# A change to a kernel

A Trainium2 kernel in raw Bass. Each change is traced through the code before it is run; then its result is given, and at the end why.

## The inputs

From the reference program:

~~~python
kernel_name = 'mk_gnn_preln_d4_gnn_r16_9cd523'
~~~

The reference program's inputs, by name, type and shape:

~~~text
x: float32 [625, 512]
src: int32 [20000]
dst: int32 [20000]
edge_weight: float32 [20000]
node_vec1: float32 [625, 1]
L0_gnn_W_conv: float32 [512, 128]
L0_gnn_b_conv: float32 [128]
L0_gnn_W_lin: float32 [128, 512]
L0_gnn_b_lin: float32 [512]
L1_gnn_W_l: float32 [512, 512]
L1_gnn_W_r: float32 [512, 512]
L1_gnn_b: float32 [512]
L2_gnn_f_w1: float32 [64, 16]
L2_gnn_f_b1: float32 [16]
L2_gnn_f_w2: float32 [16, 16]
L2_gnn_f_b2: float32 [16]
L2_gnn_s1_w: float32 [4, 16, 512]
L2_gnn_s1_b: float32 [4, 512]
L2_gnn_b1_w: float32 [4, 16, 512]
L2_gnn_b1_b: float32 [4, 512]
L2_gnn_wq: float32 [4, 512, 512]
L2_gnn_bq: float32 [4, 512]
L2_gnn_wk: float32 [4, 512, 512]
L2_gnn_bk: float32 [4, 512]
L2_gnn_wv: float32 [4, 512, 512]
L2_gnn_bv: float32 [4, 512]
L2_gnn_wo: float32 [4, 512, 512]
L2_gnn_bo: float32 [4, 512]
L2_gnn_s2_w: float32 [4, 16, 512]
L2_gnn_s2_b: float32 [4, 512]
L2_gnn_b2_w: float32 [4, 16, 512]
L2_gnn_b2_b: float32 [4, 512]
L2_gnn_m_w1: float32 [4, 512, 512]
L2_gnn_m_b1: float32 [4, 512]
L2_gnn_m_w2: float32 [4, 512, 512]
L2_gnn_m_b2: float32 [4, 512]
L3_gnn_W_f: float32 [512, 4, 64]
L3_gnn_att_src_f: float32 [4, 64]
L3_gnn_att_dst_f: float32 [4, 64]
L3_gnn_bias_f: float32 [256]
L3_gnn_W_b: float32 [512, 4, 64]
L3_gnn_att_src_b: float32 [4, 64]
L3_gnn_att_dst_b: float32 [4, 64]
L3_gnn_bias_b: float32 [256]
L3_gnn_W_fuse: float32 [512, 512]
L3_gnn_b_fuse: float32 [512]
L3_gnn_bn_gamma: float32 [512]
L3_gnn_bn_beta: float32 [512]
~~~

## The kernel

This version passes the check below. Parts that the changes do not touch are left out, as marked.

~~~python
from contextlib import ExitStack
import numpy as np
import concourse.bass as bass
from concourse import mybir
F32 = mybir.dt.float32
F32R = mybir.dt.float32r
BF16 = mybir.dt.bfloat16
F16 = mybir.dt.float16
I32 = mybir.dt.int32
ALU = mybir.AluOpType
ACT = mybir.ActivationFunctionType
AX = mybir.AxisListType
P = 128
N = 625
NT = (N + P - 1) // P
NP = NT * P
TAIL = N - (NT - 1) * P
HALF = NP // 2
D = 512
KT = D // P
E = 20000
GROUP = 512
CH = GROUP // P
NG = (E + GROUP - 1) // GROUP
ELAST = E - (NG - 1) * GROUP
WIN = 40
PASS_MUL = 2 ** 16 // WIN + 1
assert all((i * PASS_MUL) >> 16 == i // WIN for i in range(NP + 1))
HOT = 4
assert NG % HOT == 0 and NT * 2 * WIN <= 512
ACCW = NP + WIN
BLOCKS = 4
HEADS = 4
DH = D // HEADS
L3H = 4
L3C = D // (2 * L3H)
NJ = 2 * L3H
NF = 32
C16 = 16
EPS = 1e-5
NOEDGE = -1e30
RING = 6
STAGE = 2
LAG = 3
PRE_BIG = ["src", "w", "base", "dst"] + [f"l0_{t}" for t in range(NT)] + ["z1", "cond", "hall"]
MID_BIG = ["degw", "degc", "agg"] + [f"l1_{t}" for t in range(NT)]
def norm_order(ln):
    return [f"c{ln}_0", f"c{ln}_1", f"t{ln}_0", f"c{ln}_2", f"t{ln}_1", f"c{ln}_3", f"t{ln}_2",
            f"c{ln}_4", f"t{ln}_3", f"t{ln}_4"]
def attention_order(scores_first):
    steps = []
    for k in range(HEADS * NT + LAG):
        scores = [("S", k)] if k < HEADS * NT else []
        kk = k - LAG
        turned = [("PV", kk // NT - 1)] if kk >= NT and kk % NT == 0 else []
        turned += [("T", kk)] if kk >= 0 else []
        steps += scores + turned if scores_first else turned + scores
    return steps + [("PV", HEADS - 1)]
ATT = attention_order(True)
ATT_ACT = attention_order(False)
IN_HEADS = (4, 6, 8, 10)
BLOCK_BIG = (norm_order(0) + [f"q{h}" for h in range(HEADS)] + [f"k{h}" for h in range(HEADS)]
             + [f"v{t}" for t in range(NT)] + [f"{a}{b}" for a, b in ATT] + norm_order(1)
             + [f"m{o}" for o in range(KT)])
L3_BIG = ([f"l3_{t}" for t in range(NT)] + [f"mt{t}" for t in range(NT)] + ["as"]
          + [f"am{j}" for j in range(NJ)] + ["vt"]
          + ["vb0"] + sum([[f"vb{j + 1}", f"va{j}"] if j < NJ - 1 else [f"va{j}"] for j in range(NJ)], [])
          + [f"f{o}" for o in range(KT)])
PRE_ROW = ["vec", "brow"] + [f"o{t}" for t in range(NT)]
MID_ROW = [f"z{t}" for t in range(NT)] + sum([[f"r{t}", f"a{t}"] for t in range(NT)], [])
BLOCK_ROW = [f"wo{t}" for t in range(NT)] + [f"m2_{t}" for t in range(NT)]
L3_ROW = [f"H{t}" for t in range(NT)] + sum([[f"P{j}a", f"P{j}b"] for j in range(NJ)], []) + [f"y{t}" for t in range(NT)]
NBIG, NROW = 3, 2
NE = 4
assert PRE_BIG.index("hall") == len(PRE_BIG) - 1 and PRE_BIG.index("hall") % NBIG == 2
BIG0 = {n: i for i, n in enumerate(PRE_BIG + MID_BIG)}
BIGB = len(BIG0)
BIGBLK = {n: BIGB + i for i, n in enumerate(BLOCK_BIG)}
BIG3 = {n: BIGB + BLOCKS * len(BLOCK_BIG) + i for i, n in enumerate(L3_BIG)}
ROW0 = {n: i for i, n in enumerate(PRE_ROW + MID_ROW)}
ROWB = len(ROW0)
ROWBLK = {n: ROWB + i for i, n in enumerate(BLOCK_ROW)}
ROW3 = {n: ROWB + BLOCKS * len(BLOCK_ROW) + i for i, n in enumerate(L3_ROW)}
assert len(BLOCK_BIG) % NBIG == 0 and len(BLOCK_ROW) % NROW == 0
Q_CONV, Q_LIN, Q_L, Q_R = 0, 1, 2, 2 + KT
RING_BLK = 2 + 2 * KT
PERBLK = 6 * KT
F_LOADS = 3 + 2 * 4
VECS = 3 * BLOCKS * KT + 4 * KT + 1
RING_L3 = RING_BLK + BLOCKS * PERBLK
S_COND = RING_BLK
S_BLK = S_COND + 4
S_PERBLK = PERBLK + 4
# ... lines 94 to 98 left out
XN_L3 = LN_BLK + BLOCKS * 2 * NT
def wide(ap640):
    return ap640.rearrange("p (h n) -> p h n", h=2)
def build(nc, a, out):
    ctx = ExitStack()
    with ctx:
        def sb(name, shape, dt):
            return ctx.enter_context(nc.sbuf_tensor(name, shape, dt))
        def sem(name):
            return ctx.enter_context(nc.semaphore(name))
        x = sb("x", [P, NT, D], F32)
        z = sb("z", [P, NT, D], F32)
        arena1 = sb("arena1", [P, 2 * 2 * HEADS * NP], F32R)
# ... lines 112 to 116 left out
        raw = sb("raw", [P, STAGE, D], F32)
# ... lines 118 to 120 left out
        xn = sb("xn", [P, 2, D], F32)
        ident = sb("ident", [P, P], F32)
# ... lines 123 to 152 left out
        l3s = edge_col[:, 0:5 * NT * NJ].rearrange(
            "p (i t j) -> p i t j", i=5, t=NT)
# ... lines 155 to 183 left out
        sg = z[:, 0:2, :]
        maskT = acc[:, 0:NT * NP].rearrange("p (t n) -> p t n", t=NT)
        ebuf = [xn[:, :, :].rearrange("p b n -> p (b n)")[:, 0:NP]] + [
            hot_dst[:, :, :, :].rearrange("p b j n -> p (b j n)").bitcast(F32)[:, i * NP:(i + 1) * NP] for i in range(2)] + [
            raw[:, :, :].rearrange("p b n -> p (b n)")[:, 0:NP]]
        vbrow = [bias[:, :, :].rearrange("p b n -> p (b n)")[:, i * NP:(i + 1) * NP] for i in range(2)]
        l3d = [b[:, :, :].rearrange("p b n -> p (b n)")[:, NP:NP + HALF] for b in (raw, xn)]
        l3rows = arena1[0:2 * NJ, 0:2 * NP].rearrange("p (s n) -> p s n", s=2)
        l3pick = arena1[0:2 * NJ, 2 * NP:2 * NP + 2 * NJ]
        Hx = acc[:, NT * NP:NT * NP + NT * NJ // 2 * 3 * L3C].rearrange("p (t k c) -> p t k c", t=NT, k=NJ // 2)
        fT = z[:, :, :].rearrange("p t n -> p (t n)").rearrange("p (k n) -> p k n", k=KT)
        comb = fT
        combT = yT
        psum = ctx.enter_context(nc.psum_tensor("psum", [P, 2 * NBIG + NROW, D], F32))
        big = [psum[:, 2 * i:2 * i + 2, :] for i in range(NBIG)]
        row = [psum[:, 2 * NBIG + i, :] for i in range(NROW)]
        rows_wide = psum[:, 2 * NBIG:2 * NBIG + 2, 0:HALF]
        def bwide(u):
            return big[u % NBIG][:, :, 0:HALF]
        def bflat(u):
            return big[u % NBIG][:, :, :].rearrange("p h n -> p (h n)")[:, 0:NP]
        def scat(b):
            return big[b // 2][:, b % 2, 0:NT * 2 * WIN]
        def brow(u):
            return row[u % NROW][:, :]
        big_full = sem("big_full")
        big_read = sem("big_read")
        row_full = sem("row_full")
        row_read = sem("row_read")
# ... lines 213 to 283 left out
        l3hi_up = sem("l3hi_up")
# ... lines 285 to 288 left out
        am_up = sem("am_up")
        v_up = sem("v_up")
        e_up = sem("e_up")
        em_up = sem("em_up")
        p_up = sem("p_up")
        p_used = sem("p_used")
        l3d_up = sem("l3d_up")
        comb_lo_up = sem("comb_lo_up")
        comb_hi_up = sem("comb_hi_up")
        bn_up = sem("bn_up")
        bn_eps_up = sem("bn_eps_up")
        bn_rstd_up = sem("bn_rstd_up")
        sh_up = sem("sh_up")
        fn_up = sem("fn_up")
        stored = sem("stored")
        def ld_count(n):
            dmas = {S_COND + i: 5 for i in range(4)}
            for b in range(BLOCKS):
                dmas |= {S_BLK + b * S_PERBLK + PERBLK + i: 5 for i in range(4)}
            return sum(16 * dmas.get(i, 1) for i in range(n % STAGE, n + 1, STAGE))
        LD_PERBLK = ld_count(S_BLK + S_PERBLK) - ld_count(S_BLK)
        def ringpart(m):
            return ringw[:, m % RING, 0, :], ringw[:, m % RING, 1, :]
        def wait_apart(eng, semaphore, value):
            eng.wait_ge(semaphore, value)
            if not isinstance(value, int):
                eng.nop(nofuse=True)
        block = ctx.enter_context(nc.Block())
        def item_used(eng, n):
            j, st = divmod(n, NT)
            if st < NT - 1:
                eng.wait_ge(p_used, j * (NT - 1) + st + 1)
            else:
                eng.wait_ge(row_full, ROW3[f"P{j}b"] + 1)
        def pool_l3(g, rstd_of, rest):
            def item(i):
                rest(S_L3 + i, ringpart(RING_L3 + i))
# ... lines 326 to 328 left out
            item(3)
            g.wait_ge(row_full, ROWB + BLOCKS * len(BLOCK_ROW))
            for t in range(NT):
                g.tensor_scalar(mask[:, t, :], mask[:, t, :], DH ** -0.5, flag[:, 3, t:t + 1], ALU.mult, ALU.add).then_inc(m3_up, 1)
            g.memset(Hx[:, :, :, L3C:2 * L3C], 1.0).then_inc(one_up, 1)
            for i in range(KT):
                item(KT + i)
            for n in range(NJ * NT):
                j, st = divmod(n, NT)
                if st < NT - 1:
                    g.wait_ge(e_up, j * (NT - 1) + st + 1)
                else:
                    g.wait_ge(big_read, BIG3[f"va{j}"] + 1)
                m = mask[:, st, :] if j < L3H else maskT[:, st, :]
                g.tensor_tensor(ebuf[n % NE], ebuf[n % NE], m, ALU.add).then_inc(em_up, 1)
            for o in range(KT):
                g.wait_ge(bn_up, 3 * o + 3)
# ... lines 346 to 348 left out
        def act_l3(act, high, turned_relu):
            def item(i):
                high(S_L3 + i, ringpart(RING_L3 + i)[0])
            act.wait_ge(row_read, ROWB + BLOCKS * len(BLOCK_ROW))
            for i, n in enumerate(("L3_gnn_att_src_", "L3_gnn_att_dst_")):
                for d in range(2):
                    act.dma_start(bias[:, i, d * L3H * L3C:(d + 1) * L3H * L3C],
                                  a[n + "fb"[d]].rearrange("h c -> (h c)").partition_broadcast(P)).then_inc(bias_ld, 16)
            act.activation(l3pick, ident[0:2 * NJ, 0:2 * NJ], ACT.Copy).then_inc(l3hi_up, 1)
            for t in range(NT):
                if t < 4:
                    item(2 + t)
                turned_relu(BIG3[f"l3_{t}"], 0, t)
            for t in range(NT):
                act.wait_ge(row_full, ROW3[f"H{t}"] + 1)
                act.activation(Hx[:, t, :, :].rearrange("p k (s c) -> p k s c", s=3)[:, :, 0:3:2, :],
                               brow(ROW3[f"H{t}"]).rearrange("p (k s c) -> p k s c", k=NJ // 2, s=2), ACT.Copy).then_inc(hx_up, 1)
            act.wait_ge(big_read, BIG3["mt0"])
            for t in range(NT):
                act.wait_ge(big_full, BIG3[f"mt{t}"] + 1)
                act.activation(maskT[:, t, :], bflat(BIG3[f"mt{t}"]), ACT.Copy).then_inc(big_read, 1)
            item(6)
            item(7)
            for name, rows in (("as", NJ), ("vt", 2 * NJ)):
                act.wait_ge(big_full, BIG3[name] + 1)
                act.activation(l3rows[0:rows, 0, :], bflat(BIG3[name])[0:rows, :], ACT.Copy).then_inc(l3hi_up, 1)
            act.wait_ge(as_up, 2)
            def comb_high(k):
                act.wait_ge(row_read, ROW3[f"P{2 * k + 1}b"] + 1)
                act.activation(combT[:, 0, k, :], comb[:, k, :], ACT.Identity, bias=l3col[:, 0, k:k + 1]).then_inc(comb_hi_up, 1)
            for n in range(NJ * NT):
                j, st = divmod(n, NT)
                act.wait_ge(em_up, n + 1)
                act.activation(ebuf[n % NE], ebuf[n % NE], ACT.Exp, bias=l3s[:, 4, st, j:j + 1]).then_inc(p_up, 1)
                if st == NT - 2 and j % 2 == 0 and j:
                    comb_high(j // 2 - 1)
            comb_high(KT - 1)
            for o in range(KT):
                act.wait_ge(sh_up, 3 * o + 3)
                act.activation(fT[:, o, :], fT[:, o, :], ACT.Relu, bias=bnc[:, 3, o:o + 1], scale=bnc[:, 2, o:o + 1]).then_inc(fn_up, 1)
        def pe_l3(pe, turn_norm):
            for t in range(NT):
                turn_norm(BIG3[f"l3_{t}"], XN_L3 + t, t)
            pe.wait_ge(split_done, S_L3 + KT)
            for t in range(NT):
                u = ROW3[f"H{t}"]
                free_row(pe, u)
                pe.wait_ge(big_read, BIG3[f"l3_{t}"] + 1)
                w = L3H * L3C
                for d in range(2):
                    def weight(k):
                        return [r[:, (k % 2) * w:(k % 2 + 1) * w] for r in ringpart(RING_L3 + 2 * d + k // 2)]
                    ins = row_mm(pe, brow(u)[:, d * w:(d + 1) * w], sum([parts(tile_of(yT, k, t), weight(k)) for k in range(KT)], []))
                ins.then_inc(row_full, 1)
            pe.wait_ge(m3_up, NT)
            for t in range(NT):
# ... lines 405 to 416 left out
            def spread(u, i, n):
                free_big(pe, u)
                pick = l3pick[0:n, i:i + 1].broadcast_to([n, P])
                wide_mm(pe, u, [(pick, l3rows[0:n, part, :]) for part in range(2)]).then_inc(big_full, 1)
            for j in range(NJ):
                spread(BIG3[f"am{j}"], j, NJ)
            u = BIG3["vt"]
            free_big(pe, u)
            pe.wait_ge(v_up, 2)
            for t in range(NT):
                ins = pe.transpose(bflat(u)[0:2 * NJ, t * P:(t + 1) * P], l3v[:, t, :], ident[:, :])
            ins.then_inc(big_full, 1)
            pe.wait_ge(big_read, u + 1)
            pe.wait_ge(one_up, 1)
            spread(BIG3["vb0"], NJ, 2 * NJ)
            spread(BIG3["vb1"], NJ + 1, 2 * NJ)
            spread(BIG3["va0"], 0, 2 * NJ)
            for n in range(NJ * NT):
                j, st = divmod(n, NT)
                if st == 0:
                    if j + 2 < NJ:
                        spread(BIG3[f"vb{j + 2}"], NJ + j + 2, 2 * NJ)
                    if j + 1 < NJ:
                        spread(BIG3[f"va{j + 1}"], j + 1, 2 * NJ)
                    free_row(pe, ROW3[f"P{j}b"])
                pe.wait_ge(p_up, n + 1)
                lhs = Hx[:, st, j // 2, (j % 2) * L3C:(j % 2 + 2) * L3C]
                for h in range(2):
                    ins = pe.matmul(rows_wide[:, h, :], lhs, ebuf[n % NE][:, h * HALF:(h + 1) * HALF], start=(st == 0), stop=(st == NT - 1))
                ins.then_inc(*((p_used, 1) if st < NT - 1 else (row_full, 2)))
            for o in range(KT):
                u = BIG3[f"f{o}"]
                free_big(pe, u)
                pe.wait_ge(comb_lo_up, KT)
                pe.wait_ge(split_done, S_L3 + KT + o + 1)
                wide_mm(pe, u, sum([parts(wcol(RING_L3 + KT + o, k), both(combT, k)) for k in range(KT)], [])).then_inc(big_full, 1)
            pe.wait_ge(fn_up, KT)
            for t in range(NT):
                u = ROW3[f"y{t}"]
                free_row(pe, u)
                for o in range(KT):
                    ins = pe.transpose(brow(u)[:, o * P:(o + 1) * P], fT[:, o, t * P:(t + 1) * P], ident[:, :])
                ins.then_inc(row_full, 1)
        def dve_l3(dve, tile_stats, relu_norm, step):
            f32 = lambda ap: ap.bitcast(F32)
# ... lines 462 to 466 left out
            for t in range(NT):
# ... lines 468 to 471 left out
                for i in range(2):
                    dve.tensor_tensor(ebuf[i][:, 0:D], brow(u), bias[:, i, :], ALU.mult).then_inc(*((row_read, 1) if i else (prod_up, 1)))
                dve.wait_ge(prod_up, t + 1)
                dve.wait_ge(row_read, u + 1)
                for i in range(2):
                    dve.tensor_reduce(l3s[:, i, t, :], ebuf[i][:, 0:D].rearrange("p (j c) -> p j c", j=NJ), AX.X, ALU.add).then_inc(att_up, 1)
            dve.wait_ge(att_up, 2 * NT)
            dve.tensor_scalar(l3s[:, 3, :, :], l3s[:, 0, :, :], 0.8, None, ALU.mult).then_inc(as_up, 1)
            dve.tensor_scalar(l3s[:, 4, :, :], l3s[:, 0, :, :], 0.2, None, ALU.mult).then_inc(as_up, 1)
            def rows_rest(name, rows, nth):
                u = BIG3[name]
                dve.wait_ge(big_read, u)
                dve.wait_ge(l3hi_up, nth)
                dve.tensor_tensor(l3rows[0:rows, 1, :], bflat(u)[0:rows, :], f32(l3rows[0:rows, 0, :]), ALU.subtract).then_inc(big_read, 1)
            rows_rest("as", NJ, 2)
            dve.wait_ge(m3_up, NT)
            for j in range(NJ):
                u = BIG3[f"am{j}"]
                dve.wait_ge(big_full, u + 1)
                if j:
                    dve.wait_ge(big_read, u)
                for t in range(NT):
# ... lines 494 to 496 left out
                    ins = dve.tensor_tensor_reduce(wide(ebuf[t % 3]), bwide(u), wide(m), 1.0, -3e38, ALU.add, ALU.max, l3s[:, 2, t, j:j + 1])
                    ins.then_inc(*((am_up, 1) if t < NT - 1 else (big_read, 1)))
            dve.wait_ge(big_read, BIG3[f"am{NJ - 1}"] + 1)
            step(dve.tensor_tensor(l3s[:, 2, :, :], l3s[:, 2, :, :], l3s[:, 1, :, :], ALU.add))
            step(dve.scalar_tensor_tensor(l3s[:, 2, :, :], l3s[:, 2, :, :], 0.2, l3s[:, 2, :, :], ALU.mult, ALU.max))
            dve.tensor_tensor(l3v[:, :, 0:NJ], l3s[:, 1, :, :], l3s[:, 2, :, :], ALU.subtract).then_inc(v_up, 1)
            dve.scalar_tensor_tensor(l3v[:, :, NJ:2 * NJ], l3s[:, 1, :, :], 0.2, l3s[:, 2, :, :], ALU.mult, ALU.subtract).then_inc(v_up, 1)
            rows_rest("vt", 2 * NJ, 3)
            dve.wait_ge(split_done, S_L3 + 2 * KT)
            def combine(j):
                mine, other = [slice(i * L3C, (i + 1) * L3C) for i in (j % 2, 1 - j % 2)]
                dve.wait_ge(row_full, ROW3[f"P{j}b"] + 1)
                if j:
                    dve.wait_ge(row_read, ROW3[f"P{j - 1}b"] + 1)
                for h in range(2):
                    dve.tensor_scalar(l3d[h][mine], rows_wide[other, h, :], 1e-16, None, ALU.add).then_inc(l3d_up, 1)
                for h in range(2):
                    dve.wait_ge(l3d_up, 4 * j + h + 1)
                    dve.reciprocal(l3d[h][mine], l3d[h][mine]).then_inc(l3d_up, 1)
                for h in range(2):
                    dve.wait_ge(l3d_up, 4 * j + h + 3)
                    dve.tensor_tensor(comb[mine, j // 2, h * HALF:(h + 1) * HALF], rows_wide[mine, h, :], l3d[h][mine], ALU.mult).then_inc(row_read, 1)
            def comb_rest(k):
                dve.wait_ge(comb_hi_up, k + 1)
                dve.scalar_tensor_tensor(combT[:, 1, k, :], comb[:, k, :], l3col[:, 0, k:k + 1], f32(combT[:, 0, k, :]),
                                         ALU.add, ALU.subtract).then_inc(comb_lo_up, 1)
            def second_branch(j):
                u = BIG3[f"vb{j}"]
                dve.wait_ge(big_full, u + 1)
                if j >= 2:
                    dve.wait_ge(big_read, BIG3[f"va{j - 2}"] + 1)
                dve.tensor_copy(wide(vbrow[j % 2]), bwide(u)).then_inc(big_read, 1)
            second_branch(0)
            for n in range(NJ * NT):
                j, st = divmod(n, NT)
                u = BIG3[f"va{j}"]
                if st == 0:
                    if j < NJ - 1:
                        second_branch(j + 1)
                    dve.wait_ge(big_full, u + 1)
                    dve.wait_ge(big_read, BIG3[f"vb{j}"] + 1)
                if n >= NE:
                    item_used(dve, n - NE)
                ins = dve.scalar_tensor_tensor(wide(ebuf[n % NE]), bwide(u), l3s[:, 3, st, j:j + 1], wide(vbrow[j % 2]), ALU.add, ALU.max)
                ins.then_inc(*((e_up, 1) if st < NT - 1 else (big_read, 1)))
                if j and st == 2:
                    combine(j - 1)
                if st == NT - 1 and j % 2 == 0 and j:
                    comb_rest(j // 2 - 1)
            combine(NJ - 1)
            comb_rest(KT - 1)
            for o in range(KT):
                u = BIG3[f"f{o}"]
                dve.wait_ge(big_full, u + 1)
                dve.tensor_scalar(wide(fT[:, o, :]), bwide(u), l3col[:, 1, o:o + 1], None, ALU.add).then_inc(big_read, 1)
                dve.wait_ge(big_read, u + 1)
                for i, (lo, hi) in enumerate(((0, HALF), (HALF, N))):
                    dve.bn_stats(bn3[:, o, i, :], fT[:, o, lo:hi]).then_inc(bn_up, 1)
                dve.wait_ge(bn_up, 3 * o + 2)
                dve.bn_aggr(mv3[:, o, :], bn3[:, o, :, :]).then_inc(bn_up, 1)
# ... lines 557 to 563 left out
            for t in range(NT):
                u = ROW3[f"y{t}"]
                dve.wait_ge(row_full, u + 1)
                dve.tensor_tensor(x[:, t, :], x[:, t, :], brow(u), ALU.add).then_inc(row_read, 1)
        def finish(sp):
            for t in range(NT):
                sp.wait_ge(row_read, ROW3[f"y{t}"] + 1)
                rows = TAIL if t == NT - 1 else P
                sp.dma_start(out[t * P:t * P + rows, :], x[0:rows, t, :]).then_inc(stored, 16)
            sp.wait_ge(stored, 16 * NT)
        @block.sync
        def _(sp):
# ... lines 576 to 587 left out
            def stage(n, src, it=0):
                if n >= STAGE:
                    sp.wait_ge(split_done, n - STAGE + 1 + it * S_PERBLK)
                to = raw[:, n % STAGE, :]
                if len(src.shape) == 3:
                    to = to.rearrange("p (k c) -> p k c", k=src.shape[1])
                sp.dma_start(to, src).then_inc(raw_ld[n % STAGE], 16)
            def stage_cond(n, w, b, it=0):
                sp.wait_ge(split_done, n - STAGE + 1 + it * S_PERBLK)
                for i in range(4):
                    sp.dma_start(raw[32 * i:32 * i + C16, n % STAGE, :], w).then_inc(raw_ld[n % STAGE], 16)
                sp.dma_start(raw[C16:P:32, n % STAGE, :], b.unsqueeze(0).broadcast_to([4, D])).then_inc(raw_ld[n % STAGE], 16)
            def columns(w, h):
                return w[:, h * P:(h + 1) * P].rearrange("(k p) c -> p k c", p=P)
# ... lines 602 to 647 left out
                def rests(q, first, last):
                    for i in range(first, last):
                        rest(S_BLK + q + i, ringpart(RING_BLK + q + i), it)
                def add_bias(ln, t, b):
                    g.wait_ge(xn_up, LN_BLK + it * 2 * NT + ln * NT + t + 1)
                    g.tensor_tensor(z[:, t, :], z[:, t, :], bias[:, b, :], ALU.add).then_inc(xb_up, 1)
# ... lines 654 to 688 left out
        def _(g):
            own = [0]
            def step(ins):
                own[0] += 1
                ins.then_inc(gstep, 1)
                g.wait_ge(gstep, own[0])
# ... lines 695 to 699 left out
            g.iota(iota16[:, :], [[1, NP]], base=0, channel_multiplier=0,
                   allow_small_or_imprecise_dtypes=True).then_inc(const0, 1)
            step(g.memset(fcol[:, :], 0.0))
            g.iota(fcol[0:NF, 0:1].bitcast(I32), [[1, 1]], base=1, channel_multiplier=1).then_inc(const1, 1)
# ... lines 704 to 717 left out
            def rstd_of(i, slot):
                wait_apart(g, aggr_up, i + 1)
                g.tensor_scalar(veps[:, slot:slot + 1], mv[:, slot, 1:2], EPS, 1.0, ALU.add, ALU.mult).then_inc(eps_up, 1)
                g.wait_ge(eps_up, i + 1)
                g.tensor_tensor(rstd[:, slot:slot + 1], veps[:, slot:slot + 1], half[:, 0:1], ALU.pow).then_inc(rstd_up, 1)
            def rest(n, to, it=0):
                g.wait_ge(shi_up, n + 1 + it * S_PERBLK)
                g.tensor_tensor(to[1], raw[:, n % STAGE, :], to[0].bitcast(F32), ALU.subtract).then_inc(split_done, 1)
            def rest_cond(n, kind, nth, it=0, behind=None):
                if behind is None:
                    g.wait_ge(split_done, n + it * S_PERBLK)
# ... lines 729 to 762 left out
            for t in range(NT):
                g.wait_ge(xn_up, t + 1)
                g.wait_ge(row_read, ROW0["brow"] + 1)
                g.tensor_tensor(x[:, t, :], x[:, t, :], bias[:, 0, :], ALU.add).then_inc(xb_up, 1)
            for m in range(4, RING + 1):
# ... lines 768 to 774 left out
        def act_l2(act, high):
            with act.Fori(0, BLOCKS) as it:
                nb, nr = it * len(BLOCK_BIG), it * len(BLOCK_ROW)
                def highs(q, first, last):
                    for i in range(first, last):
                        high(S_BLK + q + i, ringpart(RING_BLK + q + i)[0], it)
                def turned(ln, t):
                    u = BIGBLK[f"t{ln}_{t}"]
                    act.wait_ge(big_full, u + nb + 1)
                    act.activation(yT[:, 0, :, t * P:(t + 1) * P], bflat(u)[:, 0:D].rearrange("p (k n) -> p k n", k=KT),
                                   ACT.Copy).then_inc(yhi_up, 1)
                act.wait_ge(row_read, ROWB + nr)
                for i, b in enumerate(("bv", "bo", "m_b2")):
                    act.dma_start(bias[:, i, :], a["L2_gnn_" + b][it].partition_broadcast(P)).then_inc(bias_ld, 16)
# ... lines 789 to 800 left out
                for t in range(NT):
                    act.wait_ge(big_read, BIGBLK[f"v{t}"] + nb + 1)
                    act.activation(vrow[:, 0, t, :], vbuf[:, t % 2, :], ACT.Copy).then_inc(vhi_up, 1)
                for what, k in ATT_ACT:
                    if what == "S":
# ... lines 806 to 811 left out
                    elif what == "T":
                        u = BIGBLK[f"T{k}"]
                        act.wait_ge(big_full, u + nb + 1)
                        act.activation(pT[:, 0, :, (k % NT) * P:(k % NT + 1) * P], bflat(u).rearrange("p (k n) -> p k n", k=NT),
                                       ACT.Copy).then_inc(phi_up, 1)
                    else:
                        u = BIGBLK[f"PV{k}"]
                        act.wait_ge(big_full, u + nb + 1)
                        act.activation(wide(qT[:, 0, k, :]), bwide(u), ACT.Copy).then_inc(ohi_up, 1)
                for t in range(NT):
                    turned(1, t)
                    if t == 2:
                        act.wait_ge(row_full, ROWBLK["wo4"] + nr + 1)
                    if t >= 2:
                        highs((W1, W1, W2)[t - 2], (2, 3, 0)[t - 2], (3, 4, 1)[t - 2])
                highs(W2, 1, 2)
                for o in range(KT):
                    act.wait_ge(big_read, BIGBLK[f"m{o}"] + nb + 1)
                    act.activation(kT[:, 0, o, :], rbuf[:, o % 2, :], ACT.Copy).then_inc(hhi_up, 1)
                    if o < 2:
                        highs(W2, 2 + o, 3 + o)
# ... lines 833 to 838 left out
        def _(act):
            def high(n, to, it=0):
                act.wait_ge(raw_ld[n % STAGE], ld_count(n) + it * LD_PERBLK)
                act.activation(to, raw[:, n % STAGE, :], ACT.Copy).then_inc(shi_up, 1)
            act.wait_ge(const1, 4)
            act.dma_start(tmp64[0][:, 0:N], a["node_vec1"].rearrange("n o -> o n").broadcast_to([2 * NF, N])).then_inc(f_ld, 16)
            act.dma_start(f_w1[:, :], a["L2_gnn_f_w1"]).then_inc(f_ld, 16)
            act.dma_start(fcol[0:C16, 3:4], a["L2_gnn_f_b1"].unsqueeze(1)).then_inc(f_ld, 16)
            for i in range(4):
                act.dma_start(f_w2[:, 32 * i:32 * i + C16], a["L2_gnn_f_w2"]).then_inc(f_ld, 16)
                act.dma_start(fcol[32 * i:32 * i + C16, 2:3], a["L2_gnn_f_b2"].unsqueeze(1)).then_inc(f_ld, 16)
            for m in range(2):
                high(m, ringpart(m)[0])
            act.wait_ge(emb_up, 1)
            act.activation(tmp64[4], tmp64[3], ACT.Sin).then_inc(sin_done, 1)
            def turned_relu(u, i, t):
                act.wait_ge(big_full, u + 1)
                act.activation(yT[:, 0, :, t * P:(t + 1) * P], bflat(u)[:, 0:D].rearrange("p (k n) -> p k n", k=KT),
                               ACT.Relu).then_inc(yhi_up, 1)
# ... lines 858 to 861 left out
            act.wait_ge(big_full, BIG0["hall"] + 1)
            act.activation(h0[:, 0, :, :], bflat(BIG0["hall"]).rearrange("p (t n) -> p t n", t=NT), ACT.Copy).then_inc(h0hi_up, 1)
            for m in range(2, 4):
                high(m, ringpart(m)[0])
# ... lines 866 to 877 left out
            for t in range(NT):
                act.activation(adj[:, 0, t, :], w_acc[:, t, :], ACT.Copy, scale=degs[:, 3, t:t + 1]).then_inc(whi_up, 1)
            for m in range(4, RING):
                high(m, ringpart(m)[0])
            act.wait_ge(big_full, BIG0["agg"] + 1)
            act.activation(wide(aT[:, 0, :]), bwide(BIG0["agg"]), ACT.Copy).then_inc(ahi_up, 1)
            high(RING, ringpart(RING)[0])
            for t in range(NT):
                act.activation(adj[:, 0, t, :], cnt_acc[:, t, :], ACT.Copy,
                               accum_out=flag[:, 0, t:t + 1]).then_inc(chi_up, 1)
            act.wait_ge(row_full, ROW0["o4"] + 1)
            high(RING + 1, ringpart(RING + 1)[0])
            for t in range(NT):
                turned_relu(BIG0[f"l1_{t}"], NT + t, t)
            for t in range(NT):
                act.wait_ge(row_full, ROW0[f"z{t}"] + 1)
                act.activation(vrow[:, 0, t, :], brow(ROW0[f"z{t}"]), ACT.Copy).then_inc(zhi_up, 1)
                if t == NT - 1:
                    for m in range(RING + 2, RING_BLK):
# ... lines 897 to 899 left out
            for t in range(NT):
                if t:
                    high(S_COND + t - 1, condw[:, t - 1, :])
                act.wait_ge(row_read, ROW0[f"a{t}"] + 1)
                if t >= 2:
                    act.wait_ge(l1p_up, t - 1)
# ... lines 906 to 910 left out
        def wide_mm(pe, u, terms):
            for i, (l, r) in enumerate(terms):
                for h in range(2):
                    ins = pe.matmul(big[u % NBIG][:, h, 0:HALF], l, r[:, h * HALF:(h + 1) * HALF],
                                    start=(i == 0), stop=(i == len(terms) - 1))
            return ins
        def row_mm(pe, to, terms):
            for i, (l, r) in enumerate(terms):
                ins = pe.matmul(to, l, r, start=(i == 0), stop=(i == len(terms) - 1))
            return ins
        def parts(l, r):
            return [(l[0], r[0]), (l[0], r[1]), (l[1], r[0])]
        def free_big(pe, u, it=0):
            if u >= NBIG:
                pe.wait_ge(big_read, u - NBIG + 1 + it)
        def free_row(pe, u, it=0):
            if u >= NROW:
                pe.wait_ge(row_read, u - NROW + 1 + it)
        def turn(pe, u, src, n):
            for k in range(n):
                ins = pe.transpose(bflat(u)[:, k * P:(k + 1) * P], src[:, k * P:(k + 1) * P], ident[:, :])
            return ins
        def wcol(m, k):
            return [w[:, k * P:(k + 1) * P] for w in ringpart(m)]
        def tile_of(t2, k, t):
            return [t2[:, s, k, t * P:(t + 1) * P] for s in range(2)]
        def both(t2, k):
            return [t2[:, s, k, :] for s in range(2)]
# ... lines 939 to 942 left out
                def cond(ln, t):
                    u = BIGBLK[f"c{ln}_{t}"]
                    free_big(pe, u, nb)
                    if t == 0:
                        pe.wait_ge(split_done, S_COND + 2 * ln + 2 + ns)
                    for i in range(2):
                        ins = pe.matmul(big[u % NBIG][:, i, :], condT[:, t * P:(t + 1) * P], condw[:, 2 * ln + i, :], start=True, stop=True)
                    ins.then_inc(big_full, 1)
                def turn_y(ln, t):
                    u = BIGBLK[f"t{ln}_{t}"]
                    free_big(pe, u, nb)
                    pe.wait_ge(big_read, BIGBLK[f"c{ln}_{t}"] + nb + 1)
                    turn(pe, u, ybuf[:, t % 2, :], KT).then_inc(big_full, 1)
# ... lines 956 to 987 left out
                def out_row(t):
                    u = ROWBLK[f"wo{t}"]
                    free_row(pe, u, nr)
                    row_mm(pe, brow(u)[:, :], sum([parts(tile_of(qT, h, t), ringpart(RING_BLK + WO + h)) for h in range(HEADS)], [])).then_inc(row_full, 1)
# ... lines 992 to 1027 left out
            def turn_norm(u, i, t):
                free_big(pe, u)
                pe.wait_ge(xn_up, i + 1)
                turn(pe, u, xn[:, t % 2, :], KT).then_inc(big_full, 1)
# ... lines 1032 to 1130 left out
                def scaled(ln, t):
                    i = LN_BLK + it * 2 * NT + ln * NT + t
                    normalise(i, i, (NT + ln * NT + t) % (2 * NT), z[:, t, :], t)
                    u = BIGBLK[f"c{ln}_{t}"]
                    dve.wait_ge(big_full, u + nb + 1)
                    dve.wait_ge(xn_up, i + 1)
                    if t >= 2:
                        dve.wait_ge(big_full, BIGBLK[f"t{ln}_{t - 2}"] + nb + 1)
                    dve.scalar_tensor_tensor(ybuf[:, t % 2, :], big[u % NBIG][:, 0, :], 1.0, xn[:, t % 2, :],
                                             ALU.add, ALU.mult).then_inc(y1_up, 1)
                    dve.wait_ge(y1_up, it * 2 * NT + ln * NT + t + 1)
                    dve.tensor_tensor(ybuf[:, t % 2, :], big[u % NBIG][:, 1, :], ybuf[:, t % 2, :], ALU.add).then_inc(big_read, 1)
                def turned_rest(ln, t):
                    u = BIGBLK[f"t{ln}_{t}"]
                    dve.wait_ge(yhi_up, 2 * NT + it * 2 * NT + ln * NT + t + 1)
                    dve.tensor_tensor(yT[:, 1, :, t * P:(t + 1) * P], bflat(u)[:, 0:D].rearrange("p (k n) -> p k n", k=KT),
                                      f32(yT[:, 0, :, t * P:(t + 1) * P]), ALU.subtract).then_inc(big_read, 1)
                def residual(name, t, xb, i, slot):
                    u = ROWBLK[f"{name}{t}"]
                    dve.wait_ge(row_full, u + nr + 1)
                    dve.wait_ge(xb_up, xb)
                    dve.tensor_tensor(z[:, t, :], brow(u)[:, :], z[:, t, :], ALU.add).then_inc(row_read, 1)
                    dve.wait_ge(row_read, u + nr + 1)
                    tile_stats(i, slot, z[:, t, :])
# ... lines 1155 to 1215 left out
        def _(dve):
            own = [0]
            def step(ins):
                own[0] += 1
                ins.then_inc(dstep, 1)
                dve.wait_ge(dstep, own[0])
            def f32(ap):
                return ap.bitcast(F32)
# ... lines 1224 to 1258 left out
            def tile_stats(i, slot, src):
                dve.bn_stats(stats[:, slot, :], src).then_inc(st_up, 1)
                wait_apart(dve, st_up, i + 1)
                dve.bn_aggr(mv[:, slot, :], stats[:, slot, :]).then_inc(aggr_up, 1)
            def normalise(i, ixn, slot, src, t):
                dve.wait_ge(rstd_up, i + 1)
                dve.tensor_scalar(xn[:, t % 2, :], src, mv[:, slot, 0:1], rstd[:, slot:slot + 1],
                                  ALU.subtract, ALU.mult).then_inc(xn_up, 1)
            def turned_rest(u, i, t):
                dve.wait_ge(yhi_up, i + 1)
                dve.scalar_tensor_tensor(yT[:, 1, :, t * P:(t + 1) * P], bflat(u)[:, 0:D].rearrange("p (k n) -> p k n", k=KT),
                                         0.0, f32(yT[:, 0, :, t * P:(t + 1) * P]), ALU.max, ALU.subtract).then_inc(big_read, 1)
            def relu_norm(first, slot0, names, yfirst):
                for t in range(NT + 1):
                    if t < NT:
                        if t >= 2:
                            dve.wait_ge(big_full, names[t - 2] + 1)
                        normalise(first + t, first + t, slot0 + t, x[:, t, :], t)
                    if t >= 1:
                        turned_rest(names[t - 1], yfirst + t - 1, t - 1)
# ... lines 1279 to 1286 left out
            MAGIC = 1.5 * 2.0 ** 23
            step(dve.tensor_scalar(kf, ph, float(1 / (2 * np.pi)), MAGIC, ALU.mult, ALU.add))
            step(dve.tensor_scalar(kf, kf, MAGIC, None, ALU.subtract))
            TURN_HI = 6.28125
# ... lines 1291 to 1325 left out
                def hot(g, b):
                    dve.wait_ge(scat_full, kp * NG + g + 1)
                    for j in range(CH - 1):
                        ins = dve.tensor_scalar(hot_src[b][:, j, :], iota16[:, :], src_col[:, j, bass.ds(g, 1)], None, ALU.is_equal)
                    ins.then_inc(hot_src_up, 1)
                    dve.tensor_tensor(hot_dst[:, b, :, 0:WIN], iota16[:, 0:WIN].unsqueeze(1).broadcast_to([P, CH, WIN]),
                                      dst_rel[:, :, bass.ds(g, 1)].broadcast_to([P, CH, WIN]), ALU.is_equal).then_inc(hot_dst_up, 1)
                def add(g, b):
                    w0 = dve.value_load(base_i[0:1, bass.ds(g, 1)], min_val=0, max_val=NP)
                    dve.wait_ge(scat_full, kp * NG + g + HOT + 1)
                    dve.wait_ge(scat_read, kp * NG + g + HOT)
                    win = adjacc[:, :, :, bass.ds(w0, WIN)]
                    dve.tensor_tensor(win, scat(b).rearrange("p (t c n) -> p t c n", t=NT, c=2), win, ALU.add).then_inc(scat_read, 1)
# ... lines 1339 to 1356 left out
            def own_sums(name, to):
                u = BIG0[name]
                dve.wait_ge(big_full, u + 1)
                for t in range(NT):
                    ins = dve.tensor_tensor_reduce(xn[:, t // KT, (t % KT) * P:(t % KT + 1) * P], bflat(u)[:, t * P:(t + 1) * P],
                                                   ident[:, :], 1.0, 0.0, ALU.mult, ALU.add, to[:, t:t + 1])
                ins.then_inc(big_read, 1)
                dve.wait_ge(big_read, u + 1)
# ... lines 1365 to 1425 left out
NAMES = (
# ... lines 1427 to 1434 left out
def kernel(**inputs):
# ... lines 1436 to 1441 left out
    for name in NAMES:
        v = np.ascontiguousarray(inputs[name])
        arrays["in_" + name] = v
        aps[name] = nc.dram_tensor("in_" + name, v.shape, mybir.dt.from_np(v.dtype), kind="ExternalInput").ap()
    out = nc.dram_tensor("out_x", (N, D), F32, kind="ExternalOutput").ap()
# ... lines 1447 to 1450 left out
~~~

## The check

Each version is built for the chip and then run in the instruction-level simulator with its race detector on. The run must end, and the outputs must be finite and agree with the reference within bounds. A version can fail by a data race, a semaphore race, a deadlock, NaN or inf, wrong values, a read of memory that it has not written, or a refusal by the build. The simulator fills memory that was never written with NaN and refuses most reads of bytes that still belong to an earlier tile.

## Change 1, to the kernel above

~~~diff
--- before.py
+++ after.py
@@ -65,12 +65,13 @@
 L3_BIG = ([f"l3_{t}" for t in range(NT)] + [f"mt{t}" for t in range(NT)] + ["as"]
           + [f"am{j}" for j in range(NJ)] + ["vt"]
           + ["vb0"] + sum([[f"vb{j + 1}", f"va{j}"] if j < NJ - 1 else [f"va{j}"] for j in range(NJ)], [])
-          + [f"f{o}" for o in range(KT)])
+          + ["rec"] + [f"rb{k}" for k in range(KT)] + [f"f{o}" for o in range(KT)])
 PRE_ROW = ["vec", "brow"] + [f"o{t}" for t in range(NT)]
 MID_ROW = [f"z{t}" for t in range(NT)] + sum([[f"r{t}", f"a{t}"] for t in range(NT)], [])
 BLOCK_ROW = [f"wo{t}" for t in range(NT)] + [f"m2_{t}" for t in range(NT)]
 L3_ROW = [f"H{t}" for t in range(NT)] + sum([[f"P{j}a", f"P{j}b"] for j in range(NJ)], []) + [f"y{t}" for t in range(NT)]
 NBIG, NROW = 3, 2
+ROW_SPLIT = (3 * P, NP - 3 * P)
 NE = 4
 assert PRE_BIG.index("hall") == len(PRE_BIG) - 1 and PRE_BIG.index("hall") % NBIG == 2
 BIG0 = {n: i for i, n in enumerate(PRE_BIG + MID_BIG)}
@@ -187,9 +188,10 @@
             hot_dst[:, :, :, :].rearrange("p b j n -> p (b j n)").bitcast(F32)[:, i * NP:(i + 1) * NP] for i in range(2)] + [
             raw[:, :, :].rearrange("p b n -> p (b n)")[:, 0:NP]]
         vbrow = [bias[:, :, :].rearrange("p b n -> p (b n)")[:, i * NP:(i + 1) * NP] for i in range(2)]
-        l3d = [b[:, :, :].rearrange("p b n -> p (b n)")[:, NP:NP + HALF] for b in (raw, xn)]
+        den_row = [b[:, :, :].rearrange("p b n -> p (b n)")[:, NP:NP + n] for b, n in zip((raw, xn), ROW_SPLIT)]
         l3rows = arena1[0:2 * NJ, 0:2 * NP].rearrange("p (s n) -> p s n", s=2)
         l3pick = arena1[0:2 * NJ, 2 * NP:2 * NP + 2 * NJ]
+        l3pair = arena1[0:NJ, 2 * NP + 2 * NJ:2 * NP + 2 * NJ + NJ * L3C]
         Hx = acc[:, NT * NP:NT * NP + NT * NJ // 2 * 3 * L3C].rearrange("p (t k c) -> p t k c", t=NT, k=NJ // 2)
         fT = z[:, :, :].rearrange("p t n -> p (t n)").rearrange("p (k n) -> p k n", k=KT)
         comb = fT
@@ -197,7 +199,7 @@
         psum = ctx.enter_context(nc.psum_tensor("psum", [P, 2 * NBIG + NROW, D], F32))
         big = [psum[:, 2 * i:2 * i + 2, :] for i in range(NBIG)]
         row = [psum[:, 2 * NBIG + i, :] for i in range(NROW)]
-        rows_wide = psum[:, 2 * NBIG:2 * NBIG + 2, 0:HALF]
+        den_col = psum[:, 2 * NBIG + 1, D - NT * NJ:D]
         def bwide(u):
             return big[u % NBIG][:, :, 0:HALF]
         def bflat(u):
@@ -292,7 +294,9 @@
         em_up = sem("em_up")
         p_up = sem("p_up")
         p_used = sem("p_used")
-        l3d_up = sem("l3d_up")
+        den_up = sem("den_up")
+        den_full = sem("den_full")
+        rec_up = sem("rec_up")
         comb_lo_up = sem("comb_lo_up")
         comb_hi_up = sem("comb_hi_up")
         bn_up = sem("bn_up")
@@ -355,6 +359,8 @@
                     act.dma_start(bias[:, i, d * L3H * L3C:(d + 1) * L3H * L3C],
                                   a[n + "fb"[d]].rearrange("h c -> (h c)").partition_broadcast(P)).then_inc(bias_ld, 16)
             act.activation(l3pick, ident[0:2 * NJ, 0:2 * NJ], ACT.Copy).then_inc(l3hi_up, 1)
+            act.activation(l3pair.rearrange("p (j c) -> p j c", j=NJ), ident[0:NJ, 0:NJ].unsqueeze(2).broadcast_to([NJ, NJ, L3C]),
+                           ACT.Copy).then_inc(l3hi_up, 1)
             for t in range(NT):
                 if t < 4:
                     item(2 + t)
@@ -369,20 +375,35 @@
                 act.activation(maskT[:, t, :], bflat(BIG3[f"mt{t}"]), ACT.Copy).then_inc(big_read, 1)
             item(6)
             item(7)
-            for name, rows in (("as", NJ), ("vt", 2 * NJ)):
+            def rows_high(name, rows):
                 act.wait_ge(big_full, BIG3[name] + 1)
                 act.activation(l3rows[0:rows, 0, :], bflat(BIG3[name])[0:rows, :], ACT.Copy).then_inc(l3hi_up, 1)
+            def sums(j):
+                mine, other = (j % 2) * L3C, (1 - j % 2) * L3C
+                act.wait_ge(row_full, ROW3[f"P{j}b"] + 1)
+                if j >= 2:
+                    act.wait_ge(den_full, j - 1)
+                for h in range(2):
+                    act.activation(den_row[h][other:other + 1], brow(ROW3[f"P{j}{'ab'[h]}"])[other:other + 1, 0:ROW_SPLIT[h]], ACT.Copy).then_inc(den_up, 1)
+                for h in range(2):
+                    act.activation(comb[mine:mine + L3C, j // 2, h * ROW_SPLIT[0]:h * ROW_SPLIT[0] + ROW_SPLIT[h]],
+                                   brow(ROW3[f"P{j}{'ab'[h]}"])[mine:mine + L3C, 0:ROW_SPLIT[h]], ACT.Copy).then_inc(row_read, 1)
+            rows_high("as", NJ)
+            rows_high("vt", 2 * NJ)
             act.wait_ge(as_up, 2)
             def comb_high(k):
-                act.wait_ge(row_read, ROW3[f"P{2 * k + 1}b"] + 1)
+                act.wait_ge(big_read, BIG3[f"rb{k}"] + 1)
                 act.activation(combT[:, 0, k, :], comb[:, k, :], ACT.Identity, bias=l3col[:, 0, k:k + 1]).then_inc(comb_hi_up, 1)
             for n in range(NJ * NT):
                 j, st = divmod(n, NT)
                 act.wait_ge(em_up, n + 1)
                 act.activation(ebuf[n % NE], ebuf[n % NE], ACT.Exp, bias=l3s[:, 4, st, j:j + 1]).then_inc(p_up, 1)
-                if st == NT - 2 and j % 2 == 0 and j:
-                    comb_high(j // 2 - 1)
-            comb_high(KT - 1)
+                if st == 0 and j:
+                    sums(j - 1)
+            sums(NJ - 1)
+            rows_high("rec", NJ)
+            for k in range(KT):
+                comb_high(k)
             for o in range(KT):
                 act.wait_ge(sh_up, 3 * o + 3)
                 act.activation(fT[:, o, :], fT[:, o, :], ACT.Relu, bias=bnc[:, 3, o:o + 1], scale=bnc[:, 2, o:o + 1]).then_inc(fn_up, 1)
@@ -428,6 +449,15 @@
             ins.then_inc(big_full, 1)
             pe.wait_ge(big_read, u + 1)
             pe.wait_ge(one_up, 1)
+            def den_turn(j):
+                at = (1 - j % 2) * L3C
+                pe.wait_ge(den_up, 2 * j + 2)
+                pe.wait_ge(row_read, ROW3[f"P{j}b"] + 1)
+                for t in range(NT):
+                    h, c = (0, t * P) if t < 3 else (1, t * P - ROW_SPLIT[0])
+                    ins = pe.matmul(den_col[:, t * NJ + j:t * NJ + j + 1], den_row[h][at:at + 1, c:c + P], ident[at:at + 1, at:at + 1],
+                                    start=True, stop=True, skip_group_check=True)
+                ins.then_inc(den_full, 1)
             spread(BIG3["vb0"], NJ, 2 * NJ)
             spread(BIG3["vb1"], NJ + 1, 2 * NJ)
             spread(BIG3["va0"], 0, 2 * NJ)
@@ -439,11 +469,27 @@
                     if j + 1 < NJ:
                         spread(BIG3[f"va{j + 1}"], j + 1, 2 * NJ)
                     free_row(pe, ROW3[f"P{j}b"])
+                    if j:
+                        den_turn(j - 1)
                 pe.wait_ge(p_up, n + 1)
                 lhs = Hx[:, st, j // 2, (j % 2) * L3C:(j % 2 + 2) * L3C]
                 for h in range(2):
-                    ins = pe.matmul(rows_wide[:, h, :], lhs, ebuf[n % NE][:, h * HALF:(h + 1) * HALF], start=(st == 0), stop=(st == NT - 1))
+                    lo = h * ROW_SPLIT[0]
+                    ins = pe.matmul(brow(ROW3[f"P{j}{'ab'[h]}"])[:, 0:ROW_SPLIT[h]], lhs, ebuf[n % NE][:, lo:lo + ROW_SPLIT[h]],
+                                    start=(st == 0), stop=(st == NT - 1))
                 ins.then_inc(*((p_used, 1) if st < NT - 1 else (row_full, 2)))
+            den_turn(NJ - 1)
+            u = BIG3["rec"]
+            free_big(pe, u)
+            pe.wait_ge(rec_up, 2)
+            for t in range(NT):
+                ins = pe.transpose(bflat(u)[0:NJ, t * P:(t + 1) * P], l3s[:, 2, t, :], ident[:, :])
+            ins.then_inc(big_full, 1)
+            pe.wait_ge(big_read, u + 1)
+            for k in range(KT):
+                u = BIG3[f"rb{k}"]
+                free_big(pe, u)
+                wide_mm(pe, u, [(l3pair[:, k * P:(k + 1) * P], l3rows[0:NJ, part, :]) for part in range(2)]).then_inc(big_full, 1)
             for o in range(KT):
                 u = BIG3[f"f{o}"]
                 free_big(pe, u)
@@ -483,7 +529,7 @@
                 dve.wait_ge(big_read, u)
                 dve.wait_ge(l3hi_up, nth)
                 dve.tensor_tensor(l3rows[0:rows, 1, :], bflat(u)[0:rows, :], f32(l3rows[0:rows, 0, :]), ALU.subtract).then_inc(big_read, 1)
-            rows_rest("as", NJ, 2)
+            rows_rest("as", NJ, 3)
             dve.wait_ge(m3_up, NT)
             for j in range(NJ):
                 u = BIG3[f"am{j}"]
@@ -501,21 +547,8 @@
             step(dve.scalar_tensor_tensor(l3s[:, 2, :, :], l3s[:, 2, :, :], 0.2, l3s[:, 2, :, :], ALU.mult, ALU.max))
             dve.tensor_tensor(l3v[:, :, 0:NJ], l3s[:, 1, :, :], l3s[:, 2, :, :], ALU.subtract).then_inc(v_up, 1)
             dve.scalar_tensor_tensor(l3v[:, :, NJ:2 * NJ], l3s[:, 1, :, :], 0.2, l3s[:, 2, :, :], ALU.mult, ALU.subtract).then_inc(v_up, 1)
-            rows_rest("vt", 2 * NJ, 3)
+            rows_rest("vt", 2 * NJ, 4)
             dve.wait_ge(split_done, S_L3 + 2 * KT)
-            def combine(j):
-                mine, other = [slice(i * L3C, (i + 1) * L3C) for i in (j % 2, 1 - j % 2)]
-                dve.wait_ge(row_full, ROW3[f"P{j}b"] + 1)
-                if j:
-                    dve.wait_ge(row_read, ROW3[f"P{j - 1}b"] + 1)
-                for h in range(2):
-                    dve.tensor_scalar(l3d[h][mine], rows_wide[other, h, :], 1e-16, None, ALU.add).then_inc(l3d_up, 1)
-                for h in range(2):
-                    dve.wait_ge(l3d_up, 4 * j + h + 1)
-                    dve.reciprocal(l3d[h][mine], l3d[h][mine]).then_inc(l3d_up, 1)
-                for h in range(2):
-                    dve.wait_ge(l3d_up, 4 * j + h + 3)
-                    dve.tensor_tensor(comb[mine, j // 2, h * HALF:(h + 1) * HALF], rows_wide[mine, h, :], l3d[h][mine], ALU.mult).then_inc(row_read, 1)
             def comb_rest(k):
                 dve.wait_ge(comb_hi_up, k + 1)
                 dve.scalar_tensor_tensor(combT[:, 1, k, :], comb[:, k, :], l3col[:, 0, k:k + 1], f32(combT[:, 0, k, :]),
@@ -539,12 +572,20 @@
                     item_used(dve, n - NE)
                 ins = dve.scalar_tensor_tensor(wide(ebuf[n % NE]), bwide(u), l3s[:, 3, st, j:j + 1], wide(vbrow[j % 2]), ALU.add, ALU.max)
                 ins.then_inc(*((e_up, 1) if st < NT - 1 else (big_read, 1)))
-                if j and st == 2:
-                    combine(j - 1)
-                if st == NT - 1 and j % 2 == 0 and j:
-                    comb_rest(j // 2 - 1)
-            combine(NJ - 1)
-            comb_rest(KT - 1)
+            dve.wait_ge(den_full, NJ)
+            sums = l3s[:, 2, :, :].rearrange("p t j -> p (t j)")
+            dve.tensor_scalar(sums, den_col, 1e-16, None, ALU.add).then_inc(rec_up, 1)
+            dve.wait_ge(rec_up, 1)
+            dve.reciprocal(sums, sums).then_inc(rec_up, 1)
+            rows_rest("rec", NJ, 5)
+            for k in range(KT + 1):
+                if k < KT:
+                    u = BIG3[f"rb{k}"]
+                    dve.wait_ge(big_full, u + 1)
+                    dve.wait_ge(row_read, ROW3[f"P{2 * k + 1}b"] + 1)
+                    dve.tensor_tensor(wide(comb[:, k, :]), bwide(u), wide(comb[:, k, :]), ALU.mult).then_inc(big_read, 1)
+                if k:
+                    comb_rest(k - 1)
             for o in range(KT):
                 u = BIG3[f"f{o}"]
                 dve.wait_ge(big_full, u + 1)
~~~

### Trace

1. The diff in its own order.
 - `L3_BIG` gains `rec`, `rb0..rb3` before `f0`; `ROW_SPLIT = (384, 256)`.
 - `l3d` becomes `den_row`: raw words 640:1024 and xn words 640:896. `l3pair` is arena1[0:8, 1296:1808].
 - `rows_wide` becomes `den_col`: bank 7, columns 472:512. Semaphores `den_up`, `den_full`, `rec_up` replace `l3d_up`.
 - ACT: writes l3pair, gains `sums(j)`, copies `rec`, and moves comb_high after the loop.
 - PE: gains `den_turn`, splits the P matmuls 384/256, adds the rec transposes and rb spreads.
 - DVE: l3hi_up thresholds 3, 4, 5; `combine` removed; one reciprocal over [128, 40]; comb multiplied in place.

2. Which banks hold P and den_col? ROWB = 7 + 15 = 22, and the blocks add 40, so H0 is 62, P0a 67, P0b 68, P7b 82, y0 83. P{j}a is odd, so bank 7 columns 0:384; P{j}b is bank 6 columns 0:256. den_col at 472:512 overlaps neither. Both fit one 2 KiB bank.

3. Does the shared bank 7 break accumulation? As the Trainium skill's PSUM page says, a start matmul clears bits for the whole bank in its quadrants, but not data. `den_turn(j - 1)` is issued at st == 0, before the start=True matmul of head j, and after head j-1's stop at st = 4. No P group is open then. Later starts clear only the bits of den_col, and every den matmul overwrites its own column t*8+j. All 40 columns get written for j = 0..7, t = 0..4. Accumulation holds.

4. Is there a bank collision around den_turn? It waits `row_read >= P{j}b + 1`, which is ACT's second comb copy, the last ACT read of both rows. For j=0 that is 69. PE itself is next to write bank 7. DVE reads den_col only at `den_full >= 8`; PE then works on `rec` in a big bank, and y0 comes after fn_up. Row tiles: consecutive den_turns at partitions 64 and 0 write one bank, but den_turn(j) waits for ACT's read of head j, which follows row_full from PE's intervening matmuls. They cannot overlap.

5. Are the sums in the right partition? For even j, lhs is Hx columns 0:128, H then ones: sums at 64..127, `other` = 64. For odd j, it is 64:192, ones then H: sums at 0..63, `other` = 0. den_turn's `at` gives 64 and 0 alike. lhsT is [1,128], rhs the diagonal one of ident at the same partition, output [128,1], all fp32. For t=3, c = 384-384 = 0 in the 256 part; t=4 gives 128:256. Correct.

6. Can den_row be overwritten early? sums(j) reuses the partition of j-2. It waits `den_full >= j - 1`: j=2 waits 1, which is den_turn(0); j=7 waits 6, which is den_turn(5). PE waits `den_up >= 2j+2`, both pieces. ebuf[0] and ebuf[3] are words 0:640 only, so disjoint. The old tenants of raw: DVE waited `split_done, S_L3 + 2*KT` before the first ebuf of the item loop, and ACT reaches sums(0) only after em_up >= 6, fed by DVE through Pool. That closes the removed DVE-side ordering for both raw and z.

7. Does ACT's new place deadlock? At j=1: PE waits row_read 69; ACT does exp(5) first, needing em_up 6, hence DVE n=5. DVE needs item_used(1), p_used 2, already given, and vb2 and va1, spread at PE's j=0. vb3 needs va0 read (DVE n=4), and va2 needs vb2 read, the first act of DVE n=5. Then ACT runs sums(0) after row_full 69, given by PE n=4. Middle j=4: n=20 needs item_used(16), head 3 st 1, given. End: sums(7) waits row_full 83 and den_full 6; PE then den_turn(7); DVE sees den_full 8. No cycle.

8. Are row_read and row_full increments still in one order? DVE takes it to 67 for H; PE's free_row of P0b waits 67 before row_full rises, so ACT's increments 68, 69 follow. P7 ends at 83; the y increments by DVE come behind fn_up. The free_row for P{j}b waits P{j-1}b + 1, covering both pieces. Ordered.

9. l3hi_up: ACT gives l3pick 1, l3pair 2, as 3, vt 4, rec 5. DVE asks 3, 4, 5. The PE lines near `as` are left out, so any wait there is not judged. l3pair is F32R produced by an ACT Copy from ident with stride 0 of 64; PE reads it after `big_read >= rec+1`, behind l3hi_up 5. arena1 has 10240 words, so 1808 fits. The definitions of its other tenants are left out; ACT's start wait covers all m2 rows.

10. The rec path. den_col to l3s[:,2] through `rec_up` 1, then reciprocal to 2, which PE awaits before transposing. Column t*8+j matches "(t j)". l3s[:,2] was last read by the l3v instructions, on DVE before. The five [8,128] outputs of bflat fall at 0..512 in the first bank and 512:640 in the second. ACT's write of l3rows[0:8,0] follows big_full of rec, so PE's va7 spread has completed. DVE writes part 1 after l3hi_up 5 and after ACT's PSUM read. PE waits rec+1 before rb0.

11. rb ring. With vb0 as 0, va7 is 15, rec 16, rb0 17, rb3 20. PE's free_big for rec needs vb7 read; rb3 needs rb0 read; both come from DVE. DVE k=0 raises big_read, ACT comb_high(0) waits `rb0 + 1`, and DVE comb_rest(0) runs after its k=1 multiply, waiting comb_hi_up 1. Last: k=4 runs comb_rest(3). No circular wait. f0 follows by name.

12. Values. l3pair column c of block k selects head 2k + c//64, matching `mine` and j//2. hi plus lo rebuilds the reciprocal; others multiply by 0 with finite values thanks to 1e-16. The DVE multiply has one PSUM input. comb is fully written: 0:384 and 384:640, both halves, before `row_read >= P{2k+1}b + 1`. Deferring comb_high keeps `comb_lo_up` 4 for PE's f matmuls.

13. Weighing: no fault found. The riskiest new access is den_turn's write into bank 7, closed by `pe.wait_ge(row_read, ROW3[f"P{j}b"] + 1)` and by its place before the next start=True. What remains open is arena1's hidden tenants and the acceptance of the one-column fp32 matmul. The forecast is that it should pass.

Verdict before the run: it passes the check (chance of passing: 84 in 100).

### Result

The version passed the check.

## Why change 1 passed

A near version failed with a data race:

~~~text
PsumBankConflict: PSUM bank conflict (core 0): PE WRITE(psum) and the earlier Activation READ(psum) both use PSUM bank 7, partitions 64-95, and nothing orders them: the earlier instruction is Activation instruction #654 and engine PE is only synchronized with Activation instructions through #653.
Prior Instruction I-1985 : ACT Activation out=[dt.float32@z_set+165760:[[2560, 64], [1, 384]]] in=[dt.float32@psum_set+265728:[[4096, 64], [1, 384]], 0, 1, 0] func=ActivationFunctionType.Copy  update:S[row_read]++1
[cut]
~~~

From that version to this one:

~~~diff
--- before.py
+++ after.py
@@ -399,5 +399,5 @@
                 act.wait_ge(em_up, n + 1)
                 act.activation(ebuf[n % NE], ebuf[n % NE], ACT.Exp, bias=l3s[:, 4, st, j:j + 1]).then_inc(p_up, 1)
-                if st == 1 and j:
+                if st == 0 and j:
                     sums(j - 1)
             sums(NJ - 1)
@@ -453,4 +453,5 @@
                 at = (1 - j % 2) * L3C
                 pe.wait_ge(den_up, 2 * j + 2)
+                pe.wait_ge(row_read, ROW3[f"P{j}b"] + 1)
                 for t in range(NT):
                     h, c = (0, t * P) if t < 3 else (1, t * P - ROW_SPLIT[0])
@@ -469,4 +470,6 @@
                         spread(BIG3[f"va{j + 1}"], j + 1, 2 * NJ)
                     free_row(pe, ROW3[f"P{j}b"])
+                    if j:
+                        den_turn(j - 1)
                 pe.wait_ge(p_up, n + 1)
                 lhs = Hx[:, st, j // 2, (j % 2) * L3C:(j % 2 + 2) * L3C]
@@ -476,6 +479,4 @@
                                     start=(st == 0), stop=(st == NT - 1))
                 ins.then_inc(*((p_used, 1) if st < NT - 1 else (row_full, 2)))
-                if st == 2 and j:
-                    den_turn(j - 1)
             den_turn(NJ - 1)
             u = BIG3["rec"]
~~~

The riskiest point is the final `den_turn(NJ - 1)`. Its matmuls write bank 7 on all 128 partitions while ACT's `sums(7)` copies head 7 out of that bank. `den_up >= 2 * j + 2` covers only the two `den_row` copies. `pe.wait_ge(row_read, ROW3[f"P{j}b"] + 1)` also covers both comb copies. Inside the loop `free_row(pe, ROW3[f"P{j}b"])` already gives that order, but after the loop only this line does.

The near version lacked it. Its message names an ACT copy of 384 columns on 64 partitions that updates `row_read`, the h = 0 comb copy of an odd head. PE was synchronized only through the instruction before, the second `den_row` copy. The pair is likely `den_turn(7)`. The rule, two engines unordered on one bank and quadrant, is in the message and in the Trainium skill's PSUM page.

The near version also ran `den_turn(j - 1)` after st == 2, inside head j's open group in bank 7. By that page, `start=True` clears the whole bank's bits, so st 3 would overwrite the partial sum. Here the call stands before head j's start.

On a chip. No chip run of this version is shown, and a pass in the simulator leaves that open.

The trace in hindsight. The forecast was right. Step 4 decided the bank conflict with the `row_read` wait, and step 3 the cleared accumulation bits with the place at st == 0. Step 4 worked mainly from j = 0 and did not say that only the call after the loop depends on the new wait; the near run shows that. Step 9 left arena1's other tenants and the PE lines near `as` open, and step 13 left open whether the build accepts the one-column fp32 matmul. The pass settles these for the build and the simulator only.

To carry over. When a PE write is added to a PSUM bank that another engine drains, check that its wait covers the last read of that bank, above all for the call after the loop, and that its `start=True` does not fall inside a group open in that bank.
